# A change to a kernel

A Trainium2 kernel in raw Bass. Each change is traced through the code before it is run; then its result is given, and at the end why.

## The inputs

From the reference program:

~~~python
kernel_name = 'mk_gnn_preln_d4_gnn_r32_8c9f20'
~~~

The reference program's inputs, by name, type and shape:

~~~text
x: float32 [3125, 128]
src: int32 [100000]
dst: int32 [100000]
edge_type_4: int32 [100000]
L0_gnn_W_l1: float32 [128, 256]
L0_gnn_b_l1: float32 [256]
L0_gnn_W_r1: float32 [128, 256]
L0_gnn_W_l2: float32 [256, 128]
L0_gnn_b_l2: float32 [128]
L0_gnn_W_r2: float32 [256, 128]
L1_gnn_W_et: float32 [4, 128, 128]
L1_gnn_b_et: float32 [4, 128]
L1_gnn_W_ih: float32 [384, 128]
L1_gnn_b_ih: float32 [384]
L1_gnn_W_hh: float32 [384, 128]
L1_gnn_b_hh: float32 [384]
L1_gnn_i_w: float32 [128, 256]
L1_gnn_i_b: float32 [128]
L1_gnn_j_w: float32 [128, 128]
L1_gnn_j_b: float32 [128]
L2_gnn_W1: float32 [128, 128]
L2_gnn_b1: float32 [128]
L2_gnn_W2: float32 [128, 128]
L2_gnn_b2: float32 [128]
L3_gnn_W: float32 [128, 128]
L3_gnn_b: float32 [128]
~~~

## The kernel

This version passes the check below. Parts that the changes do not touch are left out, as marked.

~~~python
from contextlib import ExitStack
import concourse.bass as bass
from concourse import mybir
ALU = mybir.AluOpType
ACT = mybir.ActivationFunctionType
AX = mybir.AxisListType
F32, F16 = mybir.dt.float32, mybir.dt.float16
I32, U8, F8 = mybir.dt.int32, mybir.dt.uint8, mybir.dt.float8e4
P = 128
N = 3125
D = 128
E = 100000
KT = 4
NB = (N + P - 1) // P
NLAST = N - (NB - 1) * P
CH = 448
NCH = (N + CH - 1) // CH
NT = NCH * CH
NP = NB * P
ER, EC = 125, 800
WD = 2
NW = NT // WD
WP = 112
WG = NW // WP
CAP = 128
CELL = (KT + 1) * NB * WD
TCELL = KT * NB * WD
GD = 32
GW = GD // WD
NG = NT // GD
GC = CH // GD
# ... lines 32 to 37 stand in the diff
RING = 4
UNTYPED = KT
NQ = NB // 4 + 1
# ... lines 41 to 52 stand in the diff
        self.eng, self.sem, self.n, self.i, self.m = eng, sem, 0, None, 0
    def __call__(self, ins):
        self.n += 1
# ... lines 56 to 63 left out
def build(nc, a, out, packed, adj, table, sums):
    ctx = ExitStack()
    with ctx:
# ... lines 67 to 69 left out
        def S(name):
            if name not in sems:
                sems[name] = ctx.enter_context(nc.semaphore(name))
            return sems[name]
        ctx.enter_context(nc.allow_non_contiguous_dma(reason="small bias columns and row heads"))
        ident = sb("ident", [P, P], F32)
        ones = sb("ones", [P, P], F32)
        ones16 = sb("ones16", [P, 2], F16)
        epsc = sb("epsc", [P, 1], F32)
        iota_i = sb("iota_i", [P, CELL], I32)
        iota16 = sb("iota16", [P, CELL], F16)
        pairs = lambda n: iota16[:, 0:n].rearrange("p (c two) -> p c two", two=2).unsqueeze(1).broadcast_to([P, GW, n // 2, 2])
        wbase_i = sb("wbase_i", [WP, WG], I32)
        wbase = sb("wbase", [WP, WG], F32)
        x_nm = sb("x_nm", [P, NB, D], F32)
        hn = sb("hn", [P, NB, D], F32)
        op = sb("op", [P, NB, 2, D], F16)
        T = sb("T", [P, 4 * NP], F32)
        T0, T1, T2, T3 = (T[:, i * NP:(i + 1) * NP] for i in range(4))
# ... lines 89 to 95 stand in the diff
        deg_nm = sb("deg_nm", [P, NB], F32)
        rdeg_nm = sb("rdeg_nm", [P, NB], F32)
        dis_nm = sb("dis_nm", [P, NB], F32)
        st = sb("st", [P, 4, NB], F32)
# ... lines 100 to 122 left out
        brz = sb("brz", [D, 2], F32)
        brow = sb("brow", [1, 5, D], F32)
        BL2, BI, BJ, B2, B3 = range(5)
# ... lines 126 to 132 stand in the diff
        ring_b = ring[:, :, :].rearrange("p s b -> p (s b)")
        OHB = GW * OHW * 2
        oh = ring_b[:, 0:2 * OHB].bitcast(F16).rearrange("p (s w c) -> p s w c", s=2, c=OHW)
        SB = (KT + 1) * NB * GD
# ... lines 137 to 146 left out
        g_iota = carve(NT, F32, ER)
        g_hot = carve(NT, F16, ER)
        g_src, g_dst, g_typ = (carve(EC, I32, ER) for _ in range(3))
        g_x = carve(2 * D, F16, ER)
        g_idx = carve(1, I32, ER)
        g_thot = carve(KT, F16, ER)
# ... lines 153 to 155 left out
        ps = ctx.enter_context(nc.psum_tensor("ps", [P, 8, 512], F32))
        adj_w = adj.rearrange("k c p (g b) -> p k c g b", g=GC)
        NSTEP = 3
        block = ctx.enter_context(nc.Block())
        @block.sync
        def _(sp):
            def gate(sem, value):
                sp.wait_ge(sem, value)
                sp.sem_inc(S("sp_passed"), 1)
            for t, name in ((e_dst, "dst"), (e_src, "src"), (e_typ, "edge_type_4")):
                sp.dma_start(t, a[name].rearrange("(r c) -> r c", c=EC)).then_inc(S("edges_in"), 16)
            sp.dma_start(rf_i[:, :], a["dst"].rearrange("(o r c) -> o r c", o=1, c=EC)[:, :, 0]).then_inc(S("heads_in"), 16)
            sp.wait_ge(S("pack_ready"), 1)
            sp.wait_ge(S("pad"), 1)
            sp.dma_start(packed[0:E].rearrange("(r c) -> r c", c=EC), e_dst).then_inc(S("packed_out"), 16)
            sp.dma_start(packed[E:E + CAP].rearrange("(o c) -> o c", o=1), pad_i[:, :]).then_inc(S("packed_out"), 16)
            for z in range(SS):
                sp.sem_inc(S(f"stage_out{z}"), 16)
# ... lines 174 to 181 left out
            sp.sem_inc(S("adjacency_out"), 1)
            sp.wait_ge(S("flag"), 1)
            fast = sp.value_load(flag_i[:, :], min_val=0, max_val=1)
            def general(name, ready, types=1):
                with sp.If(fast < 1):
# ... lines 187 to 192 left out
                    for t, e in ((g_src, "src"), (g_dst, "dst"), (g_typ, "edge_type_4")):
                        sp.dma_start(t, a[e].rearrange("(r c) -> r c", c=EC)).then_inc(S("g_edges"), 16)
                    if name != "count":
                        sp.wait_ge(S("g_table"), 16 * call)
                        sp.sem_inc(S("g_rows"), 1)
# ... lines 198 to 202 left out
            def piece(k, c, slot, sem):
                with sp.If(fast > 0):
                    sp.dma_start(ring[:, slot:slot + 1, :], adj[k, c].rearrange("c p b -> p c b")).then_inc(S(sem), 16)
                with sp.Else():
                    sp.dma_start(ringf[:, slot:slot + 1, :], sums[k % KT, c].rearrange("c p d -> p c d")).then_inc(S(sem), 16)
            general("count", [("adjacency_out", 1)])
            def untyped(name):
# ... lines 210 to 212 left out
                n0, n1 = AGG[name] * (NCH // 2 + 1), AGG[name] * (NCH // 2)
# ... lines 214 to 222 left out
            for s in range(2):
                sp.sem_inc(S(f"ag_mm{s}"), 1)
            for k in range(KT):
                sp.sem_inc(S(f"ty_mm{k}"), 1)
# ... lines 227 to 236 left out
            for k in range(2):
                sp.wait_ge(S(f"ty_mm{k}"), 1 + NSTEP * NCH)
# ... lines 239 to 244 left out
            sp.wait_ge(S("l3_out"), NQ)
            sp.dma_start(out[0:(NB - 1) * P, :].rearrange("(b p) d -> p b d", p=P), x_nm[:, 0:NB - 1, :]).then_inc(S("stored"), 16)
            sp.dma_start(out[(NB - 1) * P:N, :], x_nm[0:NLAST, NB - 1, :]).then_inc(S("stored"), 16)
            sp.wait_ge(S("stored"), 32)
# ... lines 249 to 255 stand in the diff
            pool.wait_ge(S("ident_zero"), 1)
            g.affine_select(out=ident[:, :], in_=ident[:, :], compare_op=ALU.not_equal, fill=1.0, base=0,
                            pattern=[[-1, P]], channel_multiplier=1).then_inc(S("ident"), 1)
            pool.wait_ge(S("rowidx"), 1)
            for w in range(WG):
                if w >= 4:
                    pool.wait_ge(S("row_used"), w - 3)
# ... lines 263 to 265 left out
            pool.wait_ge(S("startidx"), 1)
            pool.wait_ge(S("packed_out"), 32)
            for w in range(WG):
# ... lines 269 to 277 stand in the diff
                while half >= 1:
                    dst = hit[:, :, 0:half] if half > 1 else cnt8[:, :, j:j + 1]
                    pool_link(g.tensor_tensor(dst, hit[:, :, 0:half], hit[:, :, half:2 * half], ALU.add))
                    half //= 2
            pool.sem_inc(S("cnt8"), 1)
            pool.wait_ge(S("flag"), 1)
            fast = pool.value_load(flag_i[:, :], min_val=0, max_val=1)
            with pool.If(fast < 1):
                for name, first in GP.items():
                    pool.wait_ge(S("g_edges"), 48 * (GCALL.index(name) + 1))
                    g.iota(g_iota.bitcast(I32), [[1, NT]], base=0, channel_multiplier=0).then_inc(S("g_iota"), 1)
# ... lines 289 to 291 left out
                    for k in range(KT if name.startswith("l1") else 1):
                        with pool.Fori(0, EC) as e:
                            pool.wait_ge(S("g_idx"), e + (first + k) * EC + 1)
                            pool.sem_inc(S("pool_passed"), 1)
                            pool.indirect_dma_start(out=g_x, out_offset=None, in_=table,
                                                    in_offset=bass.IndirectOffsetOnAxis(ap=g_idx, axis=0)
                                                    ).then_inc(S(f"g_x{(first + k - 1) // GX}"), 16)
# ... lines 299 to 312 stand in the diff
                    if q == 0:
                        for s, v in waits:
                            pe.wait_ge(S(s), v)
                return f
            pe.wait_ge(S("heads"), 1)
            pe.wait_ge(S("ones"), 1)
            mm(ps[:, 0, 0:ER], ones[0:1, :], rf[:, :], start=True, stop=True).then_inc(S("heads_mm"), 1)
            pe.wait_ge(S("ident"), 1)
            pe.wait_ge(S("raw_in"), 16 * 6)
            for q in range(4):
# ... lines 323 to 325 left out
                for j in js:
                    t = nc.tensor.transpose(ps[:, 1 + q % 2, (j % 4) * P:(j % 4 + 1) * P], raww[:, j, :], ident[:, :])
                t.then_inc(S("wt"), 1)
# ... lines 329 to 337 stand in the diff
                    t = nc.tensor.transpose(ps[:, 5 + q % 2, (g - g0) * WP:(g - g0 + 1) * WP],
                                            wa[kq][:, g * CAP:(g + 1) * CAP], ident[0:WP, 0:WP])
                t.then_inc(S("keys_t"), 1)
# ... lines 341 to 360 left out
            for q in range(8):
                d, g0 = q // 4, 4 * (q % 4)
# ... lines 363 to 371 left out
            nc.tensor.transpose(ps[0:1, 5, 128:256], fl[:, 1:2], ident[:, :]).then_inc(S("fl_b"), 1)
            pe.wait_ge(S("flag"), 1)
            fast = pe.value_load(flag_i[:, :], min_val=0, max_val=1)
            def general(name, parts, types=1):
                with pe.If(fast < 1):
                    pe.wait_ge(S("g_zero"), GCALL.index(name) + 1)
                    for k in range(types):
# ... lines 379 to 382 left out
                        with pe.Fori(0, EC) as e:
                            pe.wait_ge(S("g_hot"), e + n * EC + 1)
                            pe.sem_inc(S("pe_passed"), 1)
                            if name != "count":
                                pe.wait_ge(S(f"g_x{(n - 1) // GX}"), e * 16 + ((n - 1) % GX * EC + 1) * 16)
                                pe.sem_inc(S("pe_passed"), 1)
# ... lines 389 to 394 left out
                        pe.wait_ge(S("g_evac"), n + 1)
            general("count", 1)
            def degree_row(n0, used):
                for c in range(NCH):
                    if n0 + c >= 2:
                        pe.wait_ge(S(used), n0 + c - 1)
                    mm(ps[:, 6 + c % 2, 0:CH], ones[0:KT, :], cntT[:, c * CH:(c + 1) * CH], start=True, stop=True
                       ).then_inc(S("deg_mm"), 1)
            degree_row(0, "deg_used")
            for b in range(NB):
                t = mm(ps[:, 5, b:b + 1], cntT[:, b * P:(b + 1) * P], ones[0:KT, 0:1], start=True, stop=True)
            t.then_inc(S("degn"), 1)
            def accumulate(bank, slot, sem):
# ... lines 408 to 413 left out
                with pe.Else():
                    mm(ps[:, bank, 0:CH], ident[:, :], ringf[:, slot, :], start=True, stop=True).then_inc(S(sem), 1)
            def gate(sem, value):
                pe.wait_ge(sem, value)
                pe.sem_inc(S("pe_passed"), 1)
            def untyped(name, wait):
                wait()
# ... lines 421 to 430 left out
            def blocks(name, ready, terms, bank0=2):
                n0 = BLK[name] * NQ
                for q in range(NQ):
                    ready(q)
                    if n0 + q >= 2:
                        pe.wait_ge(S("blk_used"), n0 + q - 1)
# ... lines 437 to 442 left out
            def blk(Tb):
                return lambda b: Tb[:, b * P:(b + 1) * P]
            def largest(name, use):
                pe.wait_ge(S("scale_in"), 2 * use + 1)
                nc.tensor.transpose(ps[0:1, 4, 0:P], sc[:, 0:1], ident[:, :]).then_inc(S("scale_mm"), 1)
                pe.wait_ge(S("scale_in"), 2 * use + 2)
                mm(ps[:, 4, P:P + 1], ones[0:1, :], sc[0:1, 1:2], start=True, stop=True).then_inc(S("scale_mm"), 1)
            untyped("l0a", once(("ln_op", 2), ("tr_copied", NQ)))
            pe.wait_ge(S("ag_post"), NCH)
            pe.wait_ge(S("tr_copied"), NQ)
# ... lines 453 to 458 left out
            blocks("l0p", once(("l0d_copied", 2 * NCH)), lambda b: [(blk(T2)(b), wl2[:, 0, :]), (blk(T3)(b), wl2[:, 1, :])])
            largest("l0p", 0)
            untyped("l0b", once(("q_op", 2)))
# ... lines 462 to 473 stand in the diff
                mm(ps[:, 6 + c % 2, 0:CH], bet[:, :], cntT[:, c * CH:(c + 1) * CH], start=True, stop=True).then_inc(S("msg_bias_mm"), 1)
            pe.wait_ge(S("msg_bias"), NCH)
            for step in range(NSTEP):
                pe.wait_ge(S("ln_op"), 4)
                pe.wait_ge(S("tr_copied"), (step + 2) * NQ)
                general(f"l1s{step}", 2, KT)
                with pe.Fori(0, NCH) as i:
# ... lines 481 to 486 left out
                    pe.wait_ge(S("gru_h"), c + 1)
# ... lines 488 to 490 left out
                    for k in range(KT):
                        pe.wait_ge(S("ty_sum"), c * KT + k + 1)
                        t = mm(ps[:, 2, 0:CH], WT[:, ET + k, :], tmp[:, k, :], start=(k == 0), stop=(k == KT - 1))
                    t.then_inc(S("gru_msg"), 1)
                    pe.wait_ge(S("gru_a"), c + 1)
                    mm(ps[:, 3, 0:CH], WT[:, IH + 0, :], tmp[:, 4, :], start=False, stop=True).then_inc(S("gru_mm"), 1)
# ... lines 497 to 510 stand in the diff
                    t = mm(ov, blk(T1)(b), WT[:, JW, :], start=True, stop=True)
                t.then_inc(S("l1o_mm"), 1)
            transposes("l2h", lambda b: hn[:, b, :], once(("ln_ln", 6)))
            untyped("l2a", once(("ln_op", 6), ("tr_copied", 5 * NQ)))
            pe.wait_ge(S("ag_post"), 3 * NCH)
            with pe.Fori(0, NCH) as c:
                pe.wait_ge(S("l2d_bank"), c + 1)
                mm(ps[:, 2, 0:CH], w1[:, :], T1[:, bass.ds(c * CH, CH)], start=True, stop=True).then_inc(S("l2d"), 1)
# ... lines 519 to 525 left out
        def _(act):
            A = nc.scalar.activation
            act.dma_start(x_nm[:, 0:NB - 1, :], a["x"][0:(NB - 1) * P, :].rearrange("(b p) d -> p b d", p=P)).then_inc(S("x_in"), 16)
# ... lines 529 to 532 left out
            for name, f, lo, hi in raw:
                act.dma_start(raww[:, lo:hi, :], f(a[name])).then_inc(S("raw_in"), 16)
# ... lines 535 to 543 left out
            for name, lo, n in (("L0_gnn_b_l1", 0, 2), ("L1_gnn_b_ih", 2, 3), ("L1_gnn_b_hh", 5, 3), ("L2_gnn_b1", 8, 1)):
                act.dma_start(bcol[:, lo:lo + n], a[name].rearrange("(g o) -> o g", o=D)).then_inc(S("w_in"), 16)
# ... lines 546 to 548 left out
            act.dma_start(x_nm[0:NLAST, NB - 1, :], a["x"][(NB - 1) * P:N, :]).then_inc(S("x_in"), 16)
            for q in range(4):
                act.wait_ge(S("wt"), q + 1)
                n = min(4, 14 - 4 * q)
                A(WT[:, 4 * q:4 * q + n, :].rearrange("p a b -> p (a b)"), ps[:, 1 + q % 2, 0:n * P], ACT.Copy).then_inc(S("wt_copied"), 1)
            act.wait_ge(S("w_in"), 16 * 11)
# ... lines 555 to 568 stand in the diff
            def copy_blocks(name, dst):
                for q in range(NQ):
                    n = min(4, NB - 4 * q) * P
                    act.wait_ge(S("tr_mm"), TR[name] * NQ + q + 1)
                    A(dst(q, n), ps[:, 6 + q % 2, 0:n], ACT.Relu).then_inc(S("tr_copied"), 1)
            def high_part(use):
                act.wait_ge(S("scaled"), use + 1)
                for lo, hi in HALVES:
# ... lines 577 to 584 stand in the diff
                  ACT.Copy).then_inc(S("keys"), 1)
            copy_blocks("l0h", cols(T0))
            act.sem_inc(S("stage_ready"), 2)
            with act.Fori(0, NCH) as i:
                for gr in range(GC):
                    s = gr % SS
                    act.wait_ge(S(f"stage_out{s}"), i * (GC // SS * 16) + (gr // SS + 1) * 16)
                    act.sem_inc(S("act_passed"), 1)
                    for q in range(GQ):
                        act.wait_ge(S("quad_mm"), i * (GC * GQ) + gr * GQ + q + 1 + 2 * GQ)
                        act.sem_inc(S("act_passed"), 1)
                        src = ps[:, q % 2 * 2:q % 2 * 2 + 2, :].rearrange("p b (h c) -> p (b h) c", h=2)[:, :, 0:CELL]
                        src = src.rearrange("p w (c d) -> p c w d", d=WD)
                        dst = stage8[s][:, :, QW * WD * q:QW * WD * (q + 1)].rearrange("p c (w d) -> p c w d", w=QW)
                        A(dst, src, ACT.Copy, saturate=False).then_inc(S("stage_ready"), 1)
            act.wait_ge(S("stage_ready"), NG * GQ + 2)
            act.sem_inc(S("quads_done"), 1)
            act.wait_ge(S("cnt_pad"), 1)
            for q in range(8):
                d, g0 = q // 4, 4 * (q % 4)
# ... lines 605 to 607 left out
                A(dst, ps[0:KT, 3 + q % 2, 0:n * WP], ACT.Copy).then_inc(S("cnt_copied"), 1)
            act.wait_ge(S("degn"), 1)
            A(dis_nm[:, :], ps[:, 5, 0:NB], ACT.Sqrt, bias=ones[:, 0:1]).then_inc(S("degn_root"), 1)
            for m in range(2):
                act.sem_inc(S(f"l0d_bank{m}"), 1)
            act.wait_ge(S("t_pads"), 1)
            with act.Fori(0, NCH) as c:
                for m in range(2):
                    act.wait_ge(S("l0d"), c * 2 + m + 1)
                    A((T2, T3)[m][:, bass.ds(c * CH, CH)], ps[:, 2 + m, 0:CH], ACT.Identity, bias=bcol[:, m:m + 1]
                      ).then_inc(S("l0d_copied"), 1)
# ... lines 619 to 633 stand in the diff
            for step in range(NSTEP):
                with act.Fori(0, NCH) as i:
                    c = i + step * NCH
                    for k in range(KT):
                        act.wait_ge(S(f"ty_mm{k}"), c + 2)
                        A(tmp[:, k, :], ps[:, k % 2, 0:CH], ACT.Copy).then_inc(S("ty_sum"), 1)
                        act.wait_ge(S("ty_sum"), c * KT + k + 1)
                        act.sem_inc(S(f"ty_bank{k % 2}"), 1)
                    act.wait_ge(S("gru_mm"), c * 3 + 1)
                    A(tmp[:, 5, :], ps[:, 3, 0:CH], ACT.Sigmoid, bias=brz[:, 0:1]).then_inc(S("gru_r"), 1)
                    act.wait_ge(S("gru_mm"), c * 3 + 2)
                    A(tmp[:, 6, :], ps[:, 4, 0:CH], ACT.Sigmoid, bias=brz[:, 1:2]).then_inc(S("gru_z"), 1)
                    act.wait_ge(S("gru_pre"), c + 1)
                    A(tmp[:, 8, :], tmp[:, 7, :], ACT.Tanh, bias=bcol[:, 4:5]).then_inc(S("gru_n"), 1)
                if step < NSTEP - 1:
# ... lines 649 to 662 stand in the diff
            act.sem_inc(S("l2d_bank"), 1)
            with act.Fori(0, NCH) as c:
                act.wait_ge(S("l2d"), c + 1)
                A(T2[:, bass.ds(c * CH, CH)], ps[:, 2, 0:CH], ACT.Identity, bias=bcol[:, 8:9]).then_inc(S("l2d_bias"), 1)
                act.wait_ge(S("l2d_bias"), c + 1)
                act.sem_inc(S("l2d_bank"), 1)
# ... lines 669 to 671 left out
        def _(dve):
            v = nc.vector
            link = Chain(dve, S("dve_chain"))
            v.memset(ones[:, :], 1.0).then_inc(S("ones"), 1)
            link(v.memset(ones16[:, :], 1.0))
            link(v.memset(epsc[:, :], EPS))
            v.memset(x_nm[:, NB - 1, :], 0.0).then_inc(S("x_pad"), 1)
            v.memset(cntT[:, :], 0.0).then_inc(S("cnt_pad"), 1)
            dve.wait_ge(S("consts"), 2)
# ... lines 681 to 690 left out
            v.tensor_copy(rfb[:, :], ps[:, 0, 0:ER]).then_inc(S("heads_copied"), 1)
            dve.wait_ge(S("heads_copied"), 1)
            for w in range(WG):
                t = v.tensor_scalar(junk[:, 0:ER], rfb[0:WP, :], wbase[:, w:w + 1], None, ALU.is_lt, ALU.add,
                                    accum_out=small[0:WP, 0, w:w + 1])
                link(t)
            link(v.tensor_scalar(small[0:WP, 1, :], small[0:WP, 0, :], -1.0, 0.0, ALU.add, ALU.max))
# ... lines 698 to 724 stand in the diff
                    if scale is not None:
                        link(v.tensor_tensor(st[:, 3, lo:hi], st[:, 3, lo:hi], scale[:, lo:hi], ALU.mult))
                    v.tensor_tensor(hn[:, lo:hi, :], hn[:, lo:hi, :], wide(st[:, 3, lo:hi]), ALU.mult).then_inc(S("ln_ln"), 1)
                for h, (lo, hi) in enumerate(HALVES):
                    dve.wait_ge(S("ln_high"), n + h)
                    v.scalar_tensor_tensor(out=op[:, lo:hi, 1, :], in0=hn[:, lo:hi, :], scalar=0.0, in1=op[:, lo:hi, 0, :],
# ... lines 731 to 764 stand in the diff
            for s in range(2):
                v.memset(ps[:, 6 + s, 0:GW], 0.0)
            def most(s, g):
                return v.tensor_reduce(rowmax[:, g], ps[:, 6 + s, 0:GW], AX.X, ALU.max)
# ... lines 769 to 782 left out
            v.tensor_reduce(fl[:, 1:2], rowmax[:, :], AX.X, ALU.max).then_inc(S("fl_a"), 1)
# ... lines 784 to 792 left out
            def general(name, types=1):
                with dve.If(fast < 1):
                    dve.wait_ge(S("g_edges"), 48 * (GCALL.index(name) + 1))
                    dve.wait_ge(S("g_iota"), GCALL.index(name) + 1)
                    if name == "count":
                        dve.sem_inc(S("g_mm"), 1)
# ... lines 799 to 802 left out
                    for k in range(types):
# ... lines 804 to 807 left out
                        else:
                            g_link(v.tensor_copy(g_key, g_dst.bitcast(F32)))
                        with dve.Fori(0, EC) as e:
# ... lines 811 to 817 stand in the diff
                            dve.wait_ge(S("g_sums"), 16 * (n - 1))
                        for c in range(NCH):
                            if name == "count":
                                t = v.tensor_copy(cntT[:, c * CH:(c + 1) * CH], ps[0:KT, c, 0:CH])
                            else:
                                t = v.tensor_copy(g_out[:, c * CH:(c + 1) * CH], ps[:, c, 0:CH])
# ... lines 824 to 839 stand in the diff
            link(v.reciprocal(dis_nm[:, :], dis_nm[:, :]))
            dve.wait_ge(S("w_in"), 16 * 11)
            link(v.tensor_tensor(brz[:, :], bcol[:, 2:4], bcol[:, 5:7], ALU.add))
# ... lines 843 to 846 left out
            def post(name, row, add=None, unit=None):
# ... lines 848 to 850 left out
                def chunk(s, i, c):
                    n = c + at + 1
                    dve.wait_ge(S(f"ag_mm{s}"), i + turns[s] + 2)
                    cc = bass.ds(c * CH, CH)
# ... lines 855 to 859 left out
                    else:
                        v.tensor_tensor(T1[:, cc], ps[:, s, 0:CH], add[:, cc], ALU.add).then_inc(S("self_loop"), 1)
# ... lines 862 to 864 left out
                    dve.wait_ge(S("ag_post"), n)
                    dve.sem_inc(S(f"ag_bank{s}"), 1)
                with dve.Fori(0, NCH // 2) as i:
# ... lines 868 to 879 stand in the diff
                    return v.tensor_reduce(most_q[:, q:q + 1], hn[:, b0:b0 + n, :], AX.XY, ALU.max, apply_absolute_value=True)
                quads(name, take)
                v.tensor_reduce(sc[:, 0:1], most_q[:, 0:NQ], AX.X, ALU.max).then_inc(S("scale_in"), 1)
                dve.wait_ge(S("scale_mm"), 2 * use + 1)
                v.tensor_reduce(sc[0:1, 1:2], ps[0:1, 4, 0:P], AX.X, ALU.max).then_inc(S("scale_in"), 1)
# ... lines 885 to 888 left out
                v.reciprocal(sc[:, 3:4], sc[:, 2:3]).then_inc(S("scaled"), 1)
                for h, (lo, hi) in enumerate(HALVES):
                    dve.wait_ge(S("q_high"), 2 * use + h + 1)
                    v.scalar_tensor_tensor(out=op[:, lo:hi, 1, :], in0=hn[:, lo:hi, :], scalar=sc[:, 3:4], in1=op[:, lo:hi, 0, :],
                                           op0=ALU.mult, op1=ALU.subtract).then_inc(S("q_op"), 1)
            def add_bias(i):
                link(v.tensor_tensor(x_nm[:, :, :], x_nm[:, :, :], biasb[:, i, :].unsqueeze(1).broadcast_to([P, NB, D]), ALU.add))
            add_x = lambda q, n, b0, p3: v.tensor_tensor(x_nm[:, b0:b0 + n, :], x_nm[:, b0:b0 + n, :], p3, ALU.add)
            for s in range(2):
                dve.sem_inc(S(f"ag_bank{s}"), 1)
                dve.sem_inc(S(f"ty_bank{s}"), 1)
            dve.sem_inc(S("gru_h"), 1)
            post("l0a", row)
            product("l0p", 0, lambda q, n, b0, p3: v.tensor_copy(hn[:, b0:b0 + n, :], p3))
# ... lines 903 to 915 stand in the diff
                    link.enter(i, 4)
                    c = i + step * NCH
                    hc = T1[:, bass.ds(i * CH, CH)]
# ... lines 919 to 921 left out
                    v.tensor_tensor(tmp[:, 4, :], ps[:, 2, 0:CH], T2[:, bass.ds(i * CH, CH)], ALU.add).then_inc(S("gru_a"), 1)
# ... lines 923 to 925 left out
                    v.tensor_tensor(pre, t1, ps[:, 6, 0:CH], ALU.add).then_inc(S("gru_pre"), 1)
# ... lines 927 to 931 left out
                    dve.sem_inc(S("gru_h"), 1)
                link.leave(NCH)
                if step < NSTEP - 1:
# ... lines 935 to 953 stand in the diff
            with dve.Fori(0, NCH) as c:
                cc = bass.ds(c * CH, CH)
# ... lines 956 to 958 left out
            product("l2p", 1, lambda q, n, b0, p3: v.tensor_tensor(
                hn[:, b0:b0 + n, :], p3, dis_nm[:, b0:b0 + n].unsqueeze(2).broadcast_to([P, n, D]), ALU.mult))
            own = squares.rearrange("p (a b) -> p a b", b=D)
            link(v.tensor_tensor(own, hn[:, :, :], wide(dis_nm[:, :]), ALU.mult))
# ... lines 963 to 969 stand in the diff
            for q in range(NQ):
                n = min(4, NB - 4 * q)
                dve.wait_ge(S("blk_mm"), BLK["l3o"] * NQ + q + 1)
                add_x(q, n, 4 * q, ps[:, 2 + q % 2, 0:n * P].rearrange("p (b d) -> p b d", d=D)).then_inc(S("blk_used"), 1)
                dve.wait_ge(S("blk_used"), BLK["l3o"] * NQ + q + 1)
                dve.sem_inc(S("l3_out"), 1)
# ... lines 976 to 998 left out
~~~

## The check

Each version is built for the chip and then run in the instruction-level simulator with its race detector on. The run must end, and the outputs must be finite and agree with the reference within bounds. A version can fail by a data race, a semaphore race, a deadlock, NaN or inf, wrong values, a read of memory that it has not written, or a refusal by the build. The simulator fills memory that was never written with NaN and refuses most reads of bytes that still belong to an earlier tile. The race detector takes semaphore waits and drains, with what follows from them, as order. Queue order serves between TensorE's matmuls and transposes, except in the row-tile case below; on another engine it does not order a compute instruction's write after an earlier compute instruction's read, whatever the distance. It also counts as data races, when nothing orders them, two engines on one PSUM bank and 32-partition quadrant, reads included; two matmuls from different row tiles of one tiling mode into one bank and quadrant; and two Pool instructions in which different Q7 cores both read or both write the same 16 partitions, the cores being counted from each operand's start partition. A wait on an engine's compute instruction covers its earlier compute instructions. Most reads of SBUF or PSUM bytes last written under another tensor's name are refused, padding included.

## Change 1, to the kernel above

~~~diff
--- before.py
+++ after.py
@@ -32,6 +32,7 @@
 SS = GC // 2
 PIECE = NB * CH
 EPS = 1e-5
+KEY_QUADS = [(h, k, g) for h in range(2) for k in range(3) for g in (8 * h, 8 * h + 4)]
 OHW = P + CELL
 QW = 4
 GQ = GW // QW
@@ -41,12 +42,16 @@
 AGG = {"l0a": 0, "l0b": 1, "l2a": 2, "l2b": 3, "l3a": 4}
 BLK = {"l0p": 0, "l0o": 1, "l2p": 2, "l2o": 3, "l3o": 4}
 TR = {"l0h": 0, "l1h": 1, "l1t0": 2, "l1t1": 3, "l2h": 4}
-DEG = {"deg0": 0, "deg3": 1}
 LN = {"l0": 0, "l1": 1, "l2": 2, "l3": 3}
 GP = {"count": 0, "l0a": 1, "l0b": 2, "l1s0": 3, "l1s1": 7, "l1s2": 11, "l2a": 15, "l2b": 16, "l3a": 17}
 GCALL = list(GP)
 GX = 5
 HALVES = ((0, 12), (12, NB))
+QUADS = [(4 * q, min(4 * q + 4, NB)) for q in range(NQ)]
+EARLY = (NCH - 1) * CH // (4 * P)
+STEP_BANKS = (0, 1, 2, 7)
+OUT_BANKS = ((0, 1), (2, 7))
+WHALVES = ((0, 8), (8, WG))
 MULT_MAX = 16
 class Chain:
     def __init__(self, eng, sem):
@@ -89,7 +94,9 @@
         ring = sb("ring", [P, RING, PIECE], U8)
         ring8 = ring[:, :, :].bitcast(F8).rearrange("p s (g h d) -> p s h g d", g=GC, h=NB)
         tmp = sb("tmp", [P, 11, CH], F32)
-        squares = tmp[:, :, :].rearrange("p a b -> p (a b)")[:, 0:NP]
+        tmpf = tmp[:, :, :].rearrange("p a b -> p (a b)")
+        squares = tmpf[:, 0:NP]
+        sig2 = tmpf[:, NP:NP + 2 * 4 * P].rearrange("p (s c) -> p s c", s=2)
         keys = tmp[:, :, :].rearrange("p a b -> p (a b)").bitcast(F16)[:, 0:6 * NW].rearrange("p (q w two) -> p q w two", q=3, two=2)
         cntT = sb("cntT", [KT, NP], F32)
         row = sb("row", [P, NT], F32)
@@ -126,7 +133,6 @@
         raww = hn[:, :, :].rearrange("p a b -> p (a b)")[:, 0:14 * D].rearrange("p (w d) -> p w d", w=14)
         e_dst, e_src, e_typ = (T[0:ER, i * EC:(i + 1) * EC].bitcast(I32) for i in range(3))
         rows_i = [T[0:WP, (3 + i) * EC:(4 + i) * EC].bitcast(I32) for i in range(4)]
-        rows_f = T[0:WP, 7 * EC:8 * EC]
         junk = T[0:WP, 8 * EC:9 * EC]
         WA = WG * CAP
         wa = [T[0:WP, i * WA:(i + 1) * WA] for i in range(7)]
@@ -249,7 +255,7 @@
         @block.gpsimd
         def _(pool):
             g = nc.gpsimd
-            g.iota(iota_i[:, :], [[1, CELL]], base=0, channel_multiplier=0).then_inc(S("consts"), 1)
+            g.iota(iota_i[:, :], [[1, CELL]], base=1, channel_multiplier=0).then_inc(S("consts"), 1)
             g.iota(pad_i[:, :], [[1, CAP]], base=4095 << 14, channel_multiplier=0).then_inc(S("pad"), 1)
             g.iota(wbase_i[:, :], [[WD * WP, WG]], base=0, channel_multiplier=WD).then_inc(S("consts"), 1)
             g.memset(ident[:, :], 0.0).then_inc(S("ident_zero"), 1)
@@ -269,9 +275,9 @@
                 pool.indirect_dma_start(out=wa[0][:, w * CAP:(w + 1) * CAP].bitcast(I32), out_offset=None,
                                         in_=packed.rearrange("(e o) -> e o", o=1),
                                         in_offset=bass.IndirectOffsetOnAxis(ap=small_i[0:WP, 1, w:w + 1], axis=0)
-                                        ).then_inc(S("windows_in"), 16)
+                                        ).then_inc(S(f"windows_in{int(w >= WHALVES[0][1])}"), 16)
             pool_link = Chain(pool, S("pool_chain"))
-            pool.wait_ge(S("codes"), 1)
+            pool.wait_ge(S("pair_codes"), 1)
             for j in range(WD * KT):
                 pool_link(g.tensor_scalar(wa[3], wa[4], float(j + 1), None, ALU.is_equal))
                 half, hit = CAP // 2, wa[3].rearrange("p (g e) -> p g e", e=CAP)
@@ -299,14 +305,14 @@
         @block.tensor
         def _(pe):
             mm = nc.tensor.matmul
-            def transposes(name, src, wait):
-                wait()
-                n0 = TR[name] * NQ
+            def transposes(name, src, wait, banks=(6, 7)):
+                n0, nb = TR[name] * NQ, len(banks)
                 for q in range(NQ):
-                    if n0 + q >= 2:
-                        pe.wait_ge(S("tr_copied"), n0 + q - 1)
+                    wait(q)
+                    if q >= nb or name != "l0h" and nb == 2:
+                        pe.wait_ge(S("tr_copied"), n0 + q + 1 - nb)
                     for b in range(4 * q, min(4 * q + 4, NB)):
-                        t = nc.tensor.transpose(ps[:, 6 + q % 2, (b % 4) * P:(b % 4 + 1) * P], src(b), ident[:, :])
+                        t = nc.tensor.transpose(ps[:, banks[q % nb], (b % 4) * P:(b % 4 + 1) * P], src(b), ident[:, :])
                     t.then_inc(S("tr_mm"), 1)
             def once(*waits):
                 def f(q=0):
@@ -329,9 +335,8 @@
             pe.wait_ge(S("brow_in"), 80)
             mm(ps[:, 3, 0:4 * D], ones[0:1, :], brow[:, 0:4, :].rearrange("o a b -> o (a b)"), start=True, stop=True)
             mm(ps[:, 4, 0:D], ones[0:1, :], brow[:, 4, :], start=True, stop=True).then_inc(S("bias_mm"), 1)
-            pe.wait_ge(S("codes"), 1)
-            for q in range(12):
-                kq, g0 = q // 4, 4 * (q % 4)
+            for q, (half, kq, g0) in enumerate(KEY_QUADS):
+                pe.wait_ge(S("codes"), half + 1)
                 if q >= 2:
                     pe.wait_ge(S("keys"), q - 1)
                 for g in range(g0, min(g0 + 4, WG)):
@@ -462,12 +467,11 @@
             blocks("l0o", once(("ag_post", 2 * NCH)), lambda b: [
                 (blk(T1)(b), ident[:, :]), (blk(T2)(b), wr2[:, 0, :]), (blk(T3)(b), wr2[:, 1, :])])
             pe.wait_ge(S("deg_used"), NCH)
+            degree_row(0, "deg_copied")
+            degree_row(NCH, "deg_copied")
+            pe.wait_ge(S("deg_copied"), 2 * NCH)
             transposes("l1h", lambda b: hn[:, b, :], once(("ln_ln", 4)))
             pe.wait_ge(S("tr_copied"), 2 * NQ)
-            degree_row(0, "deg2_root")
-            pe.wait_ge(S("deg2_root"), NCH)
-            degree_row(NCH, "deg_used")
-            pe.wait_ge(S("deg_used"), 2 * NCH)
             for c in range(NCH):
                 if c >= 2:
                     pe.wait_ge(S("msg_bias"), c - 1)
@@ -497,14 +501,14 @@
                     mm(ps[:, 4, 0:CH], WT[:, IH + 1, :], tmp[:, 4, :], start=False, stop=True).then_inc(S("gru_mm"), 1)
                     mm(ps[:, 6, 0:CH], WT[:, IH + 2, :], tmp[:, 4, :], start=True, stop=True).then_inc(S("gru_mm"), 1)
                 if step < NSTEP - 1:
-                    transposes(f"l1t{step}", blk(T1), once(("gru_h", (step + 1) * NCH + 1)))
-            pe.wait_ge(S("gru_h"), NSTEP * NCH + 1)
+                    transposes(f"l1t{step}", blk(T1), lambda q: pe.wait_ge(S("gru_h"), (step + 1) * NCH + int(q >= EARLY)), STEP_BANKS)
             for q in range(NQ):
+                pe.wait_ge(S("gru_h"), NSTEP * NCH + int(q >= EARLY))
                 if q >= 2:
                     pe.wait_ge(S("l1o_used"), q - 1)
                 for b in range(4 * q, min(4 * q + 4, NB)):
-                    og = ps[:, 2 * (q % 2), (b % 4) * P:(b % 4 + 1) * P]
-                    ov = ps[:, 2 * (q % 2) + 1, (b % 4) * P:(b % 4 + 1) * P]
+                    og = ps[:, OUT_BANKS[q % 2][0], (b % 4) * P:(b % 4 + 1) * P]
+                    ov = ps[:, OUT_BANKS[q % 2][1], (b % 4) * P:(b % 4 + 1) * P]
                     mm(og, blk(T1)(b), WT[:, IW, :], start=True, stop=False)
                     mm(og, blk(T0)(b), WT[:, IW + 1, :], start=False, stop=False)
                     mm(og, ones[0:1, :], brow[:, BI, :], start=False, stop=True)
@@ -555,14 +559,18 @@
             act.wait_ge(S("bias_mm"), 1)
             A(biasb[:, 0:4, :].rearrange("p a b -> p (a b)"), ps[:, 3, 0:4 * D], ACT.Copy)
             A(biasb[:, 4, :], ps[:, 4, 0:D], ACT.Copy).then_inc(S("bias_copied"), 1)
-            def layernorm(name):
+            def layernorm(name, after_squares=None, after_roots=None):
                 n = 2 * LN[name] + 1
-                for h, (lo, hi) in enumerate(HALVES):
-                    act.wait_ge(S("ln_centred"), n + h)
+                for q, (lo, hi) in enumerate(QUADS):
+                    act.wait_ge(S("ln_centred"), LN[name] * NQ + q + 1)
                     A(squares[:, lo * D:hi * D], hn[:, lo:hi, :].rearrange("p a b -> p (a b)"), ACT.Square).then_inc(S("ln_squared"), 1)
+                if after_squares is not None:
+                    after_squares()
                 for h, (lo, hi) in enumerate(HALVES):
                     act.wait_ge(S("ln_var"), n + h)
                     A(st[:, 2, lo:hi], st[:, 1, lo:hi], ACT.Sqrt, bias=epsc[:, 0:1], scale=1.0 / D).then_inc(S("ln_std"), 1)
+                if after_roots is not None:
+                    after_roots()
                 for h, (lo, hi) in enumerate(HALVES):
                     act.wait_ge(S("ln_ln"), n + h)
                     A(op[:, lo:hi, 0, :], hn[:, lo:hi, :], ACT.Relu).then_inc(S("ln_high"), 1)
@@ -577,8 +585,7 @@
                     A(op[:, lo:hi, 0, :], hn[:, lo:hi, :], ACT.Copy, scale=sc[:, 3:4]).then_inc(S("q_high"), 1)
             cols = lambda Tb: (lambda q, n: Tb[:, 4 * q * P:4 * q * P + n])
             layernorm("l0")
-            for q in range(12):
-                kq, g0 = q // 4, 4 * (q % 4)
+            for q, (half, kq, g0) in enumerate(KEY_QUADS):
                 n = min(4, WG - g0)
                 act.wait_ge(S("keys_t"), q + 1)
                 A(keys[:, kq, g0 * WP:(g0 + n) * WP, :], ps[:, 5 + q % 2, 0:n * WP].unsqueeze(2).broadcast_to([P, n * WP, 2]),
@@ -619,15 +626,19 @@
                     act.wait_ge(S("l0d_copied"), c * 2 + m + 1)
                     act.sem_inc(S(f"l0d_bank{m}"), 1)
             high_part(0)
-            layernorm("l1")
+            def degrees(n0, f):
+                def copies():
+                    for c in range(NCH):
+                        act.wait_ge(S("deg_mm"), n0 + c + 1)
+                        f(slice(c * CH, (c + 1) * CH), ps[:, 6 + c % 2, 0:CH]).then_inc(S("deg_copied"), 1)
+                return copies
+            layernorm("l1", degrees(NCH, lambda cc, p: A(T3[:, cc], p, ACT.Copy)),
+                      degrees(2 * NCH, lambda cc, p: A(row[:, cc], p, ACT.Sqrt, bias=ones[:, 0:1])))
             for q in range(NQ):
                 n = min(4, NB - 4 * q) * P
                 act.wait_ge(S("tr_mm"), TR["l1h"] * NQ + q + 1)
                 A(T0[:, 4 * q * P:4 * q * P + n], ps[:, 6 + q % 2, 0:n], ACT.Relu)
                 A(T1[:, 4 * q * P:4 * q * P + n], ps[:, 6 + q % 2, 0:n], ACT.Relu).then_inc(S("tr_copied"), 1)
-            for c in range(NCH):
-                act.wait_ge(S("deg_mm"), NCH + c + 1)
-                A(row[:, c * CH:(c + 1) * CH], ps[:, 6 + c % 2, 0:CH], ACT.Sqrt, bias=ones[:, 0:1]).then_inc(S("deg2_root"), 1)
             for c in range(NCH):
                 act.wait_ge(S("msg_bias_mm"), c + 1)
                 A(T2[:, c * CH:(c + 1) * CH], ps[:, 6 + c % 2, 0:CH], ACT.Copy).then_inc(S("msg_bias"), 1)
@@ -649,14 +660,15 @@
                     for q in range(NQ):
                         n = min(4, NB - 4 * q)
                         act.wait_ge(S("tr_mm"), TR[f"l1t{step}"] * NQ + q + 1)
-                        A(op[:, 4 * q:4 * q + n, 0, :], ps[:, 6 + q % 2, 0:n * P].rearrange("p (b d) -> p b d", d=D), ACT.Copy
+                        A(op[:, 4 * q:4 * q + n, 0, :], ps[:, STEP_BANKS[q % 4], 0:n * P].rearrange("p (b d) -> p b d", d=D), ACT.Copy
                           ).then_inc(S("high"), 1)
+            act.wait_ge(S("gru_h"), NSTEP * NCH + 1)
             for q in range(NQ):
                 n = min(4, NB - 4 * q) * P
                 act.wait_ge(S("l1o_mm"), q + 1)
                 if q >= 2:
                     act.wait_ge(S("l1o_used"), q - 1)
-                A(tmp[:, 2 * (q % 2):2 * (q % 2) + 2, :].rearrange("p a b -> p (a b)")[:, 0:n], ps[:, 2 * (q % 2), 0:n], ACT.Sigmoid
+                A(sig2[:, q % 2, 0:n], ps[:, OUT_BANKS[q % 2][0], 0:n], ACT.Sigmoid
                   ).then_inc(S("l1o_sig"), 1)
             layernorm("l2")
             copy_blocks("l2h", cols(T0))
@@ -698,27 +710,27 @@
             v.tensor_copy(small_i[0:WP, 0, :], small[0:WP, 1, :]).then_inc(S("rowidx"), 1)
             for w in range(WG):
                 dve.wait_ge(S(f"row_in{w % 4}"), 16 * (w // 4 + 1))
-                v.tensor_copy(rows_f, rows_i[w % 4]).then_inc(S("row_used"), 1)
-                dve.wait_ge(S("row_used"), w + 1)
-                link(v.tensor_scalar(junk, rows_f, wbase[:, w:w + 1], None, ALU.is_lt, ALU.add,
+                link(v.tensor_scalar(junk, rows_i[w % 4], wbase[:, w:w + 1], None, ALU.is_lt, ALU.add,
                                      accum_out=small[0:WP, 2, w:w + 1]))
+                dve.sem_inc(S("row_used"), 1)
             link(v.scalar_tensor_tensor(out=small[0:WP, 3, :], in0=small[0:WP, 1, :], scalar=float(EC), in1=small[0:WP, 2, :],
                                         op0=ALU.mult, op1=ALU.add))
             v.tensor_copy(small_i[0:WP, 1, :], small[0:WP, 3, :]).then_inc(S("startidx"), 1)
             def wide(col):
                 return col.unsqueeze(2).broadcast_to([P, col.shape[1], D])
+            def centre(name, q):
+                lo, hi = QUADS[q]
+                link(v.tensor_reduce(st[:, 0, lo:hi], x_nm[:, lo:hi, :], AX.X, ALU.add))
+                link(v.tensor_scalar(st[:, 0, lo:hi], st[:, 0, lo:hi], 1.0 / D, None, ALU.mult))
+                v.tensor_tensor(hn[:, lo:hi, :], x_nm[:, lo:hi, :], wide(st[:, 0, lo:hi]), ALU.subtract).then_inc(S("ln_centred"), 1)
+                for r in ([q - 1] if q > 0 else []) + ([q] if q == NQ - 1 else []):
+                    lo, hi = QUADS[r]
+                    dve.wait_ge(S("ln_squared"), LN[name] * NQ + r + 1)
+                    t = v.tensor_reduce(st[:, 1, lo:hi], squares.rearrange("p (a b) -> p a b", b=D)[:, lo:hi, :], AX.X, ALU.add)
+                    if hi in (HALVES[0][1], NB):
+                        t.then_inc(S("ln_var"), 1)
             def layernorm(name, scale=None):
                 n = 2 * LN[name] + 1
-                for lo, hi in HALVES:
-                    link(v.tensor_reduce(st[:, 0, lo:hi], x_nm[:, lo:hi, :], AX.X, ALU.add))
-                link(v.tensor_scalar(st[:, 0, :], st[:, 0, :], 1.0 / D, None, ALU.mult))
-                for lo, hi in HALVES:
-                    v.tensor_tensor(hn[:, lo:hi, :], x_nm[:, lo:hi, :], wide(st[:, 0, lo:hi]), ALU.subtract
-                                    ).then_inc(S("ln_centred"), 1)
-                for h, (lo, hi) in enumerate(HALVES):
-                    dve.wait_ge(S("ln_squared"), n + h)
-                    v.tensor_reduce(st[:, 1, lo:hi], squares.rearrange("p (a b) -> p a b", b=D)[:, lo:hi, :], AX.X, ALU.add
-                                    ).then_inc(S("ln_var"), 1)
                 for h, (lo, hi) in enumerate(HALVES):
                     dve.wait_ge(S("ln_std"), n + h)
                     link(v.reciprocal(st[:, 3, lo:hi], st[:, 2, lo:hi]))
@@ -731,34 +743,31 @@
                                            op0=ALU.max, op1=ALU.subtract).then_inc(S("ln_op"), 1)
             dve.wait_ge(S("x_in"), 32)
             dve.wait_ge(S("wt_copied"), 4)
+            for q in range(NQ):
+                centre("l0", q)
             layernorm("l0")
-            pk, lo, ct, cu, ty, rel, m = wa[0], wa[6], wa[1], wa[2], wa[3], wa[4], wa[5]
             I = lambda t: t.bitcast(I32)
-            dve.wait_ge(S("windows_in"), 16 * WG)
-            dve.wait_ge(S("packed_out"), 32)
-            link(v.tensor_scalar(I(m), I(pk), 7, 31, ALU.logical_shift_right, ALU.bitwise_and))
-            link(v.tensor_copy(cu, I(m)))
-            link(v.tensor_scalar(I(m), I(pk), 12, 3, ALU.logical_shift_right, ALU.bitwise_and))
-            link(v.tensor_copy(ty, I(m)))
-            link(v.tensor_scalar(I(m), I(pk), 14, None, ALU.logical_shift_right))
-            link(v.tensor_copy(rel, I(m)))
-            r3 = lambda t: t.rearrange("p (g e) -> p g e", e=CAP)
-            link(v.tensor_tensor(r3(rel), r3(rel), wbase[:, :].unsqueeze(2).broadcast_to([WP, WG, CAP]), ALU.subtract))
-            link(v.tensor_scalar(I(m), I(pk), 127, None, ALU.bitwise_and))
-            link(v.tensor_copy(lo, I(m)))
-            link(v.tensor_copy(pk, lo))
-            link(v.tensor_scalar(m, rel, 0.0, None, ALU.is_ge))
-            link(v.scalar_tensor_tensor(out=m, in0=rel, scalar=float(WD), in1=m, op0=ALU.is_lt, op1=ALU.mult))
+            for h, (g0, g1) in enumerate(WHALVES):
+                pk, ct, cu, ty, rel, m = (wa[i][:, g0 * CAP:g1 * CAP] for i in (0, 1, 2, 3, 4, 5))
+                dve.wait_ge(S(f"windows_in{h}"), 16 * (g1 - g0))
+                link(v.tensor_scalar(I(m), I(pk), 14, None, ALU.logical_shift_right))
+                r3 = lambda t: t.rearrange("p (g e) -> p g e", e=CAP)
+                link(v.tensor_tensor(r3(rel), r3(I(m)), wbase[:, g0:g1].unsqueeze(2).broadcast_to([WP, g1 - g0, CAP]), ALU.subtract))
+                link(v.tensor_scalar(I(ty), I(pk), 12, 3, ALU.logical_shift_right, ALU.bitwise_and))
+                link(v.tensor_scalar(I(m), I(pk), 7, 31, ALU.logical_shift_right, ALU.bitwise_and))
+                link(v.scalar_tensor_tensor(out=cu, in0=I(m), scalar=float(WD), in1=rel, op0=ALU.mult, op1=ALU.add))
+                link(v.scalar_tensor_tensor(out=ct, in0=I(ty), scalar=float(NB * WD), in1=cu, op0=ALU.mult, op1=ALU.add))
+                link(v.tensor_scalar(I(m), I(pk), 127, None, ALU.bitwise_and))
+                link(v.tensor_scalar(pk, I(m), 1.0, None, ALU.add))
+                link(v.tensor_scalar(m, rel, 0.0, None, ALU.is_ge))
+                link(v.scalar_tensor_tensor(out=m, in0=rel, scalar=float(WD), in1=m, op0=ALU.is_lt, op1=ALU.mult))
+                link(v.scalar_tensor_tensor(out=cu, in0=cu, scalar=1.0, in1=m, op0=ALU.add, op1=ALU.mult))
+                v.scalar_tensor_tensor(out=ct, in0=ct, scalar=1.0, in1=m, op0=ALU.add, op1=ALU.mult).then_inc(S("codes"), 1)
+            rel, ty, m = wa[4], wa[3], wa[5]
+            dve.wait_ge(S("codes"), 2)
             link(v.tensor_reduce(fl[0:WP, 0:1], m, AX.X, ALU.add))
-            link(v.scalar_tensor_tensor(out=cu, in0=cu, scalar=float(WD), in1=rel, op0=ALU.mult, op1=ALU.add))
-            link(v.scalar_tensor_tensor(out=ct, in0=ty, scalar=float(NB * WD), in1=cu, op0=ALU.mult, op1=ALU.add))
-            link(v.scalar_tensor_tensor(out=cu, in0=cu, scalar=1.0, in1=m, op0=ALU.add, op1=ALU.mult))
-            link(v.scalar_tensor_tensor(out=ct, in0=ct, scalar=1.0, in1=m, op0=ALU.add, op1=ALU.mult))
-            link(v.tensor_scalar(cu, cu, -1.0, None, ALU.add))
-            link(v.tensor_scalar(ct, ct, -1.0, None, ALU.add))
-            link(v.scalar_tensor_tensor(out=rel, in0=rel, scalar=float(KT), in1=ty, op0=ALU.mult, op1=ALU.add))
-            link(v.scalar_tensor_tensor(out=rel, in0=rel, scalar=1.0, in1=m, op0=ALU.add, op1=ALU.mult))
-            v.engine_nop().then_inc(S("codes"), 1)
+            link(v.scalar_tensor_tensor(out=rel, in0=rel, scalar=float(KT), in1=I(ty), op0=ALU.mult, op1=ALU.add))
+            v.scalar_tensor_tensor(out=rel, in0=rel, scalar=1.0, in1=m, op0=ALU.add, op1=ALU.mult).then_inc(S("pair_codes"), 1)
             dve.sem_inc(S("quad_mm"), 2 * GQ)
             dve.wait_ge(S("keys"), 12)
             dve.wait_ge(S("tr_copied"), NQ)
@@ -811,7 +820,7 @@
                             dve.wait_ge(S("g_mm"), e + n * EC + 1)
                             v.tensor_copy(g_idx, g_src[:, bass.ds(e, 1)]).then_inc(S("g_idx"), 1)
                             if name == "count":
-                                v.tensor_scalar(g_thot, iota16[0:ER, 0:KT], g_typ.bitcast(F32)[:, bass.ds(e, 1)], None, ALU.is_equal)
+                                v.tensor_scalar(g_thot, g_iota[:, 0:KT], g_typ.bitcast(F32)[:, bass.ds(e, 1)], None, ALU.is_equal)
                             v.tensor_scalar(g_hot, g_iota, g_key[:, bass.ds(e, 1)], None, ALU.is_equal).then_inc(S("g_hot"), 1)
                         dve.wait_ge(S("g_mm"), (n + 1) * EC + 1)
                         if n > 1:
@@ -824,16 +833,14 @@
                         t.then_inc(S("g_evac"), 1)
                         dve.wait_ge(S("g_evac"), n + 1)
             general("count")
-            def mean_row(name, row):
-                n0 = DEG[name] * NCH
+            def mean_row():
                 for c in range(NCH):
-                    cc = slice(c * CH, (c + 1) * CH)
-                    dve.wait_ge(S("deg_mm"), 2 * n0 + c + 1)
-                    v.tensor_scalar(row[:, cc], ps[:, 6 + c % 2, 0:CH], 1.0, None, ALU.max).then_inc(S("deg_used"), 1)
-                    dve.wait_ge(S("deg_used"), n0 + c + 1)
-                    link(v.reciprocal(row[:, cc], row[:, cc]))
+                    dve.wait_ge(S("deg_mm"), c + 1)
+                    v.tensor_scalar(row[:, c * CH:(c + 1) * CH], ps[:, 6 + c % 2, 0:CH], 1.0, None, ALU.max).then_inc(S("deg_used"), 1)
+                dve.wait_ge(S("deg_used"), NCH)
+                link(v.reciprocal(row[:, :], row[:, :]))
             dve.wait_ge(S("adjacency_out"), 1)
-            mean_row("deg0", row)
+            mean_row()
             dve.wait_ge(S("degn_root"), 1)
             link(v.tensor_scalar(deg_nm[:, :], ps[:, 5, 0:NB], 1.0, None, ALU.max))
             link(v.reciprocal(rdeg_nm[:, :], deg_nm[:, :]))
@@ -868,12 +875,14 @@
                     for s in range(2):
                         chunk(s, i, i * 2 + s)
                 chunk(0, NCH // 2, NCH - 1)
-            def quads(name, f):
+            def quads(name, f, after=None):
                 for q in range(NQ):
                     n = min(4, NB - 4 * q)
                     dve.wait_ge(S("blk_mm"), BLK[name] * NQ + q + 1)
                     f(q, n, 4 * q, ps[:, 2 + q % 2, 0:n * P].rearrange("p (b d) -> p b d", d=D)).then_inc(S("blk_used"), 1)
                     dve.wait_ge(S("blk_used"), BLK[name] * NQ + q + 1)
+                    if after is not None:
+                        centre(after, q)
             def product(name, use, f):
                 def take(q, n, b0, p3):
                     link(f(q, n, b0, p3))
@@ -903,13 +912,13 @@
             dve.wait_ge(S("bias_copied"), 1)
             add_bias(BL2)
             post("l0b", row, unit=sc[:, 2:3])
-            quads("l0o", add_x)
+            quads("l0o", add_x, "l1")
             layernorm("l1")
             dve.wait_ge(S("tr_copied"), (TR["l1h"] + 1) * NQ)
-            for c in range(NCH):
-                dve.wait_ge(S("deg2_root"), c + 1)
-                link(v.reciprocal(row[:, c * CH:(c + 1) * CH], row[:, c * CH:(c + 1) * CH]))
-            mean_row("deg3", T3)
+            dve.wait_ge(S("deg_copied"), 2 * NCH)
+            link(v.reciprocal(row[:, :], row[:, :]))
+            link(v.tensor_scalar(T3[:, 0:NT], T3[:, 0:NT], 1.0, None, ALU.max))
+            link(v.reciprocal(T3[:, 0:NT], T3[:, 0:NT]))
             for step in range(NSTEP):
                 general(f"l1s{step}", KT)
                 with dve.Fori(0, NCH) as i:
@@ -935,19 +944,19 @@
                     for q in range(NQ):
                         n = min(4, NB - 4 * q)
                         dve.wait_ge(S("high"), step * NQ + q + 1)
-                        v.tensor_tensor(op[:, 4 * q:4 * q + n, 1, :], ps[:, 6 + q % 2, 0:n * P].rearrange("p (b d) -> p b d", d=D),
+                        v.tensor_tensor(op[:, 4 * q:4 * q + n, 1, :], ps[:, STEP_BANKS[q % 4], 0:n * P].rearrange("p (b d) -> p b d", d=D),
                                         op[:, 4 * q:4 * q + n, 0, :], ALU.subtract).then_inc(S("tr_copied"), 1)
             for q in range(NQ):
                 n = min(4, NB - 4 * q)
-                sig = tmp[:, 2 * (q % 2):2 * (q % 2) + 2, :].rearrange("p a b -> p (a b)")[:, 0:n * P]
+                sig, val = sig2[:, q % 2, 0:n * P], tmpf[:, NP + 2 * 4 * P:NP + 3 * 4 * P][:, 0:n * P]
                 dve.wait_ge(S("l1o_sig"), q + 1)
-                val = tmp[:, 4 + 2 * (q % 2):6 + 2 * (q % 2), :].rearrange("p a b -> p (a b)")[:, 0:n * P]
-                link(v.tensor_tensor(val.rearrange("p (b d) -> p b d", d=D), ps[:, 2 * (q % 2) + 1, 0:n * P].rearrange("p (b d) -> p b d", d=D),
+                link(v.tensor_tensor(val.rearrange("p (b d) -> p b d", d=D), ps[:, OUT_BANKS[q % 2][1], 0:n * P].rearrange("p (b d) -> p b d", d=D),
                                      biasb[:, BJ, :].unsqueeze(1).broadcast_to([P, n, D]), ALU.add))
                 link(v.tensor_tensor(sig, sig, val, ALU.mult))
                 v.tensor_tensor(x_nm[:, 4 * q:4 * q + n, :], x_nm[:, 4 * q:4 * q + n, :], sig.rearrange("p (b d) -> p b d", d=D),
                                 ALU.add).then_inc(S("l1o_used"), 1)
                 dve.wait_ge(S("l1o_used"), q + 1)
+                centre("l2", q)
             layernorm("l2", dis_nm[:, :])
             dve.wait_ge(S("tr_copied"), (TR["l2h"] + 1) * NQ)
             post("l2a", row, T0)
@@ -963,7 +972,7 @@
             link(v.tensor_tensor(x_nm[:, :, :], x_nm[:, :, :], own, ALU.add))
             add_bias(B2)
             post("l2b", row, unit=sc[:, 2:3])
-            quads("l2o", add_x)
+            quads("l2o", add_x, "l3")
             layernorm("l3", rdeg_nm[:, :])
             add_bias(B3)
             post("l3a", T3)
~~~

### Trace

1. The hunks, in order.
- Constants: KEY_QUADS (12 triples) is new, DEG goes. QUADS, EARLY = 6*448//512 = 5, STEP_BANKS (0,1,2,7), OUT_BANKS and WHALVES (0,8),(8,14) are added.
- Buffers: `tmpf`, and `sig2` at tmp columns 3200..4224; `rows_f` goes.
- Pool: iota base 0 becomes 1; windows_in is split in two; Pool waits on pair_codes.
- PE: transposes take a wait per quad and a bank list; key transposes wait on codes per half; the degree rows move before l1h and use deg_copied; l1t and l1o change banks and waits.
- ACT: layernorm squares per quad, with two callbacks; degree copies write T3 and row; sigmoids write sig2.
- DVE: rows are compared as int32; `centre` does mean, subtraction and variance by quad; the codes are done in halves; g_thot uses g_iota; mean_row is simplified; `centre` is called from quads and from the l1o loop.

2. Are the codes consistent with iota base 1? Keys were code-1 against 0..249 and are now code against 1..250. `tensor_scalar(pk, I(m), 1.0, None, ALU.add)` shifts the low key too, and masked codes are 0, which matches nothing. g_thot moved to g_iota, based at 0. The arithmetic agrees.

3. Are the mixed int32/fp32 operands legal? The Trainium skill's vector pages say that streams are converted to fp32 on load, exact below 2^24. I(m) after a shift by 14 is at most 4095 for the pad. The shifts write int32 from int32. The row compare keeps an fp32 accumulator output, `small`. Nothing illegal is seen.

4. Does dropping `dve.wait_ge(S("packed_out"), 32)` free wa[0] too early over e_dst? Pool waits packed_out 32 before the window DMAs, and DVE waits windows_in0 >= 16*8 or windows_in1 >= 16*6. The order follows through Pool. Half 0 touches columns 0..1023, half 1 columns 1024..1791, so half 0 does not meet the DMAs still arriving.

5. Do the key transposes meet finished codes? KEY_QUADS gives half 0 groups 0..7 and half 1 groups 8..13. PE waits codes 1, then 2; each increment is on the last instruction of its half, after linked ones. Bank 5+q%2 waits keys q-1. Pool overwrites wa[3] only after pair_codes, whose predecessor reads of ty are covered. rows_i[w%4] is released by `dve.sem_inc(S("row_used"), 1)` after link. These close.

6. Layernorm l0. `centre` for q = 0 increments ln_centred to 1 and waits for nothing; q = 1 waits ln_squared 1; q = 6 waits 6 and then 7. ACT squares quads 0..6 straight through. ln_var is raised at r = 2 (hi 12) and r = 6 (hi 25), so ACT's waits n and n+1 are met. l1 runs the same way inside quads("l0o"): ACT is past high_part(0) and waits ln_centred 8..14, without needing a later quad from DVE first.

7. Degree rows before l1h. The unchanged body is `if n0 + c >= 2: pe.wait_ge(S(used), n0 + c - 1)` and the bank is `ps[:, 6 + c % 2, 0:CH]`. For `degree_row(0, "deg_copied")`:
- c = 0 and 1: banks 6 and 7, after deg_used 7.
- c = 2: bank 6, waits deg_copied 1.
- c = 5: bank 7, waits 4.
- c = 6: bank 6, waits 5.
Each wait covers the copy two trips back, which is the same bank.

8. `degree_row(NCH, "deg_copied")` comes next, with no wait between. At c = 0, n0 + c - 1 = 6, and the bank is 6 + 0 = 6. Who read bank 6 last? Trip c = 6 of the first row, copied by ACT as the seventh deg_copied. NCH = 7 is odd, so bank parity restarts while the count continues. The wait for 6 covers copies c = 0..5 only, the last of them in bank 7.

9. Does anything else order that seventh copy before the matmul? ACT does `act.wait_ge(S("deg_mm"), n0 + c + 1)` with n0 = 7, c = 6: deg_mm 14, then reads bank 6 into T3[2688:3136]. This orders the copy after the first row's matmul, not before the next. PE in between has only the wait for 6. `pe.wait_ge(S("deg_copied"), 2 * NCH)` comes after the second row. The removed lines held `pe.wait_ge(S("deg2_root"), NCH)`, which served this place; it has no successor. So PE writes bank 6 while ACT reads bank 6 in the same quadrants, unordered. The Trainium skill's PSUM page calls this a collision without hardware arbitration. In time it is close too: ACT begins copy 7 directly after copy 6, whose completion releases PE. Trip c = 1 (bank 7) waits 7 and is safe.

10. Remaining places: T3 and row. ACT writes T3 after deg_mm, which follows PE's l0o reads of T3. It writes row after ln_var of l1, after DVE's post l0b. DVE waits deg_copied 14 before the reciprocals. These hold.

11. The step transposes use four banks: q >= 4 waits tr_copied n0+q-3, the right bank's release. Quads 0..4 need columns up to 2560, below the 2688 finished by six chunks; this fits EARLY = 5.

12. The l1o loop with `centre("l2", q)`. DVE at q = 1 raises l1o_used to 2, then waits ln_squared 14 + 0 + 1 = 15. ACT runs all seven sigmoids before `layernorm("l2")`; at q = 4 it waits l1o_used 3, which DVE raises only in its q = 2. l0 and l1 gave ln_squared 14, and only ACT's layernorm raises it. So DVE waits for ACT's square and ACT waits for DVE's q = 2: neither proceeds. This is a certain deadlock, but at the end of layer 1.

13. Weighing. Two faults stand, both independent of schedule: the unordered pair on PSUM bank 6 at the start of layer 1, and the deadlock at its end. The detector judges by order, so the bank pair is flagged whenever it runs, and it runs long before the l1o loop. A raw program has no slot allocator to find the semaphore cycle at build, so the race should be met first. The forecast is a data race between PE's second degree row, c = 0, and ACT's copy of the first row's c = 6; the deadlock is the second candidate.

Verdict before the run: it fails with a data race (chance of passing: 2 in 100).

### Result

The version failed with a data race.

~~~text
PsumBankConflict: PSUM bank conflict (core 0): Activation READ(ps) and the earlier PE WRITE(ps) both use PSUM bank 6, partitions 0-31, and nothing orders them: the earlier instruction is PE instruction #4145 and engine Activation is only synchronized with PE instructions through #4144.
Prior Instruction I-2995 :  PE Matmult wait:S[deg_copied]>=6 out=[dt.float32@ps_set+3072:[[4096, 128], [1, 448]]] in=[dt.float32@cntT_set:[[3200, 4], [1, 448]], dt.float32@ones_set:[[128, 4], [1, 128]]] start_tensor_calc=True stop_tensor_calc=True tile_size=(32, 128) tile_position=(0, 0)  update:S[deg_mm]++1
Current Instruction I-5978 : ACT Activation wait:S[deg_mm]>=14 out=[dt.float32@T_set+12288:[[12800, 128], [1, 448]]] in=[dt.float32@ps_set+3072:[[4096, 128], [1, 448]], 0, 1, 0] func=ActivationFunctionType.Copy  update:S[deg_copied]++1
~~~

## Trying a fix

Step 8 found it: PE #4145, waiting `deg_copied` 6, writes bank 6; ACT's `deg_mm>=14` copy, known to follow only #4144, still reads it. The second row needs a wait for `NCH` copies. Step 12's deadlock is mended too, by interleaving ACT's squares with its sigmoids.

~~~diff
--- before.py
+++ after.py
@@ -469,4 +469,5 @@
             pe.wait_ge(S("deg_used"), NCH)
             degree_row(0, "deg_copied")
+            pe.wait_ge(S("deg_copied"), NCH)
             degree_row(NCH, "deg_copied")
             pe.wait_ge(S("deg_copied"), 2 * NCH)
@@ -560,9 +561,13 @@
             A(biasb[:, 0:4, :].rearrange("p a b -> p (a b)"), ps[:, 3, 0:4 * D], ACT.Copy)
             A(biasb[:, 4, :], ps[:, 4, 0:D], ACT.Copy).then_inc(S("bias_copied"), 1)
-            def layernorm(name, after_squares=None, after_roots=None):
+            def square(name, q):
+                lo, hi = QUADS[q]
+                act.wait_ge(S("ln_centred"), LN[name] * NQ + q + 1)
+                A(squares[:, lo * D:hi * D], hn[:, lo:hi, :].rearrange("p a b -> p (a b)"), ACT.Square).then_inc(S("ln_squared"), 1)
+            def layernorm(name, after_squares=None, after_roots=None, squared=False):
                 n = 2 * LN[name] + 1
-                for q, (lo, hi) in enumerate(QUADS):
-                    act.wait_ge(S("ln_centred"), LN[name] * NQ + q + 1)
-                    A(squares[:, lo * D:hi * D], hn[:, lo:hi, :].rearrange("p a b -> p (a b)"), ACT.Square).then_inc(S("ln_squared"), 1)
+                if not squared:
+                    for q in range(NQ):
+                        square(name, q)
                 if after_squares is not None:
                     after_squares()
@@ -671,5 +676,8 @@
                 A(sig2[:, q % 2, 0:n], ps[:, OUT_BANKS[q % 2][0], 0:n], ACT.Sigmoid
                   ).then_inc(S("l1o_sig"), 1)
-            layernorm("l2")
+                if q > 0:
+                    square("l2", q - 1)
+            square("l2", NQ - 1)
+            layernorm("l2", squared=True)
             copy_blocks("l2h", cols(T0))
             act.sem_inc(S("l2d_bank"), 1)
~~~

The wait for 7 orders ACT's last copy of the first row before bank 6 is written again; ACT reaches that copy without the second row. In the l1o loop, sigmoid q precedes square q-1, which DVE needs in quad q, so the cycle opens; `squares` ends at column 3200, where `sig2` begins. The remaining risk is a fault in layer 1 or later that the early stop hid, partly in left-out lines. A pass is likelier than not. Chance of passing: 77 in 100.

The patched version passed the check.

The pass confirms that the wait for `NCH` copies orders bank 6; the patched version was not run on a chip. The patch cures the race and keeps the change. The only overlap that the added wait gives up is the race itself: the second row's c = 0 now waits for the first row's last copy. The squares hunk opens the cycle of step 12 by the code, but no run showed that deadlock or tested the hunk alone.

## Why change 1 failed

The deciding rule is that two engines on one PSUM bank and quadrant must be ordered, reads included; the check states it, and so does the PSUM page of the Trainium skill. Before the change, `pe.wait_ge(S("deg2_root"), NCH)` between the two degree rows covered all seven reads.

That page has the hardware raise `PSUM_COLLISION` without arbitrating and return wrong data, so on a chip the copy can come back wrong when the two overlap; not run there.

The trace in hindsight. The forecast was right. Steps 8 and 9 decided it: the odd `NCH`, the wait for 6 and the missing `deg2_root` wait. The deadlock of step 12 was not reached in the failing run, but the code bears it out: ACT at q = 4 waits `l1o_used` 3, while DVE at q = 1 waits `ln_squared` 15 with only 14 raised. The patched version raises the fifteenth count in ACT's q = 1, before that wait, and its run ended. The claim in step 13 that the race is met before the deadlock is settled by the result.

To carry over. When two runs over a rotation of PSUM banks are put back to back and the wait between them goes, check that the first write to each bank after the seam is still ordered after the last read of that bank before it.
